# A change to a kernel

A Trainium2 kernel in raw Bass. Each change is traced through the code before it is run; then its result is given, and at the end why.

## The inputs

The reference program's inputs, by name, type and shape:

~~~text
L0_attn_hidden_states: float32 [8, 512, 128]
L0_attn_Wq: float32 [128, 128]
L0_attn_Wk: float32 [128, 128]
L0_attn_Wv: float32 [128, 128]
L0_attn_Wg: float32 [128, 128]
L0_attn_Wo: float32 [128, 128]
L0_attn_lepe_w: float32 [128, 1, 5]
L0_attn_lepe_b: float32 [128]
L0_ffn_shared_gate: float32 [256, 128]
L0_ffn_shared_up: float32 [256, 128]
L0_ffn_shared_down: float32 [128, 256]
L0_ffn_gate_w: float32 [8, 128, 256]
L0_ffn_up_w: float32 [8, 128, 256]
L0_ffn_down_w: float32 [8, 256, 128]
L0_ffn_router_w: float32 [8, 128]
L0_ffn_routing_bias: float32 [8]
~~~

## The kernel

This version passes the check below. Parts that the changes do not touch are left out, as marked.

~~~python
from contextlib import ExitStack
import numpy as np
import concourse.bass as bass
from concourse import mybir
P = 128
ALU = mybir.AluOpType
ACT = mybir.ActivationFunctionType
AX = mybir.AxisListType
F32 = mybir.dt.float32
F32R = mybir.dt.float32r
BF16 = mybir.dt.bfloat16
I32 = mybir.dt.int32
B, S, D = 8, 512, 128
T = S // P
NH, DK = 8, 16
E = 8
I = 256
HALVES = I // P
GU = 2 * I
EW = 2 * GU + I
TAPS = 5
PAD = TAPS // 2
VW = D + 2
EPS = 1e-5
# ... lines 25 to 31 stand in the diff
NG = {l: len(GROUPS[l]) for l in (1, 3)}
XT, XB, HB, YB, GB = 4, 6, 4, 3, 2
YG = 3
def blocks(l, g):
    first, end = GROUPS[l][g]
    return 2 * T * (end - first) + E - 1
def pairs(l, g):
    return (blocks(l, g) + 1) // 2
def group_of(l, b):
    return next(g for g, (first, end) in enumerate(GROUPS[l]) if first <= b < end)
class Plan:
    def __init__(self):
        self.units, self.stage, self.load_at = [], {}, {}
        self.special, self.ready, self.pool = [], {}, 0.0
        st = self.stage
        for b, t in enumerate(STARTS):
            st["ln", 1, b], st["root", 1, b], st["shift", 1, b], st["norm", 1, b] = t, t + 0.2, t + 0.4, t + 0.5
            st["turn", 1, b], st["hi", 1, b], st["lo", 1, b] = t + 0.8, t + 1.0, t + 1.2
            self.router(1, b, t + 1.3)
            self.special += [(t + 2, ("S", 1, b, 0)), (t + 2.1, ("S", 1, b, 1))]
        todo = [(l, g) for l in (1, 3) for g in range(NG[l])]
# ... lines 53 to 60 stand in the diff
                continue
            group = todo[0] if todo else None
            if group in self.ready and k >= self.ready[group] + 1.5:
                l, g = group
                done = sum(1 for u in self.units if u and u[:3] == ("R", l, g))
                self.units.append(("R", l, g, done))
                self.load_at[l, g, done] = max(k - 4, self.ready[group] + 0.1)
                if done + 1 == pairs(l, g):
                    todo.pop(0)
                    self.gather(l, g, k + 3.4)
                    if l == 1:
                        for b in range(*GROUPS[1][g]):
# ... lines 73 to 78 stand in the diff
        g = group_of(l, b)
        if b + 1 == GROUPS[l][g][1]:
            st["clamp", l, g], st["sigmoid", l, g] = t + 0.3, t + 0.4
            st["probs", l, g], st["rank", l, g] = t + 0.6, t + 0.9
            self.scatter(l, g, t + 1.3)
# ... lines 84 to 97 stand in the diff
                self.pool += PER_DMA
            st["combine", l, b] = self.pool + 0.8
            st["store", b] = self.pool + 1.5
    def norm(self, l, b, t):
        st = self.stage
        st["ln", l, b], st["root", l, b], st["shift", l, b], st["norm", l, b] = t, t + 0.6, t + 1.0, t + 1.1
        st["turn", l, b], st["hi", l, b], st["lo", l, b] = t + 1.5, t + 1.7, t + 1.9
    def before_attention(self, b, t):
        self.norm(2, b, t)
        self.special.append((t + 2.2, ("A", b, "KV")))
    def attention(self, b, which, k):
        st = self.stage
        if which == "KV":
            st["k_tok", b], st["v_tok", b], st["rope", b] = k + 0.6, k + 0.8, k + 1.1
            self.special.append((k + 1, ("A", b, "Q")))
        elif which == "Q":
            st["q_cos", b], st["q_sin", b], st["q_add", b] = k + 0.8, k + 1.1, k + 2.1
            self.special.append((k + 1, ("A", b, "VG")))
        else:
            for name, at in (("vT", 0.8), ("og", 0.9), ("conv0", 1.1), ("tap1", 1.4), ("tap2", 1.8), ("tap3", 2.2),
                             ("tap4", 2.6), ("kv", 1.8), ("mask", 2.1), ("den", 2.4), ("invert", 2.6),
                             ("rden_turn", 2.8), ("rdenT", 3.0), ("num", 2.9), ("spread", 3.2), ("rden_bc", 3.4),
                             ("attend", 3.8), ("gate", 4.0), ("out", 4.5), ("add", 4.8)):
                st[name, b] = k + at
            self.norm(3, b, k + 4.9)
            self.router(3, b, k + 7.0)
            self.special += [(k + 8, ("S", 3, b, 0)), (k + 8.1, ("S", 3, b, 1))]
    def tenth(self, name, *key):
        return int(round(10 * self.stage[(name, *key)]))
def build(nc, x, wq, wqp, wk, wv, wg, wo, lepe_w, lepe_b, sgate, sup, sdown, gate_w, up_w, down_w,
          router, rbias, cos_f, sin_f, cos_t, sin_t, blockmask, headmask, expand, tri, ident_in, earlier,
          block_rows, rising, out):
    plan = Plan()
    units = plan.units
    slot_of = {u: k for k, u in enumerate(units) if u}
    routed = [u for u in units if u and u[0] == "R"]
    nth_routed = {u: n for n, u in enumerate(routed)}
    hidden_units = [u for u in units if u and u[0] in "RS"]
    nth_hidden = {u: n for n, u in enumerate(hidden_units)}
    shared = [u[1:3] for u in units if u and u[0] == "S" and u[3] == 1]
    nth_shared = {lb: n for n, lb in enumerate(shared)}
    nth_unit = {u: n for n, u in enumerate([u for u in units if u])}
    turns = sorted([(l, b) for l in (1, 2, 3) for b in range(B)], key=lambda lb: plan.stage[("turn", *lb)])
    xt_of = {lb: n % XT for n, lb in enumerate(turns)}
    first_slot = int(np.floor(min(plan.stage.values())))
    end_slot = int(np.ceil(max(plan.stage.values()))) + 3
    def last_reader(l, b):
        return ("A", b, "VG") if l == 2 else ("S", l, b, 1)
    with ExitStack() as ctx:
        def sb(name, shape, dt=F32):
            return ctx.enter_context(nc.sbuf_tensor(name, shape, dt))
        def ps(name, shape=(P, 512)):
            return ctx.enter_context(nc.psum_tensor(name, list(shape), F32))
        def sem(name):
            return ctx.enter_context(nc.semaphore(name))
# ... lines 153 to 164 left out
        QQ, KV, VG = slice(0, 2 * D), slice(2 * D, 4 * D), slice(3 * D, 5 * D)
# ... lines 166 to 207 left out
        hs = [sb(f"hs{i}", [P, 512]) for i in range(HB)]
        hT = [sb(f"hT{i}", [P, 512]) for i in range(2)]
        ys = [sb(f"ys{i}", [P, 2, D]) for i in range(YB)]
        yg = [sb(f"yg{i}", [P, 2, T, D]) for i in range(YG)]
        k_rot = sb("k_rot", [P, T, D])
        v_tok = sb("v_tok", [P, T, VW])
        vT = [sb(f"vT{i}", [P, S + 2 * PAD]) for i in range(2)]
        vsum = [sb(f"vsum{i}", [P, 1]) for i in range(2)]
        ogate = [sb(f"ogate{i}", [P, S]) for i in range(2)]
        kv_bd, ks_bd = sb("kv_bd", [P, D]), sb("ks_bd", [P, NH])
        den, rden = sb("den", [P, T * NH]), sb("rden", [P, T * NH])
        rdenT = sb("rdenT", [T * NH, P])
        conv, att, oT, k_tok, ks_, qc, qs, q_rot, rden_bc = [raw[:, n] for n in range(9)]
        k_tok, ks_ = [ap.rearrange("p (t d) -> p t d", t=T) for ap in (k_tok, ks_)]
        room = [max(2 * pairs(l, g) for l in (1, 3) if g < NG[l]) * P for g in range(max(NG.values()))]
        sorted_rows = [nc.dram_tensor(f"x_sorted{g}", [n, D], F32).ap() for g, n in enumerate(room)]
        x_sorted = {(l, g): sorted_rows[g][0:2 * pairs(l, g) * P] for l, g in groups}
        y_sorted = {lg: nc.dram_tensor("y_sorted%d_%d" % lg, [2 * pairs(*lg) * P, D], F32).ap() for lg in groups}
        x_loaded = [sem(f"x_loaded{b}") for b in range(B)]
        shared_loaded, router_loaded, ident_loaded = sem("shared_loaded"), sem("router_loaded"), sem("ident_loaded")
        w_loaded = [sem(f"w_loaded{n}") for n in range(E // 2)]
        attn_loaded, const_loaded = sem("attn_loaded"), sem("const_loaded")
        zero_set, blanked = sem("zero_set"), [sem(f"blanked{g}") for g in range(len(room))]
        router_hi_done, router_lo_done = sem("router_hi_done"), sem("router_lo_done")
        shared_hi_done, shared_lo_done = sem("shared_hi_done"), sem("shared_lo_done")
# ... lines 233 to 239 stand in the diff
        hT_ready, hT_done, y_ready, y_copied = sem("hT_ready"), sem("hT_done"), sem("y_ready"), sem("y_copied")
        shared_ready, updated = sem("shared_ready"), [sem(f"updated{b}") for b in range(B)]
        ln_link = {l: sem(f"ln_link{l}") for l in (1, 2, 3)}
        rstd_done = {l: sem(f"rstd_done{l}") for l in (1, 2, 3)}
        shift_done = {l: sem(f"shift_done{l}") for l in (1, 2, 3)}
        xn_done = {l: sem(f"xn_done{l}") for l in (1, 2, 3)}
        xnT_ready = {l: sem(f"xnT_ready{l}") for l in (1, 2, 3)}
        xt_hi_done = {l: sem(f"xt_hi_done{l}") for l in (1, 2, 3)}
        xt_lo_done = {l: sem(f"xt_lo_done{l}") for l in (1, 2, 3)}
        logits_ready = {l: sem(f"logits_ready{l}") for l in (1, 3)}
        bias_link = {l: sem(f"bias_link{l}") for l in (1, 3)}
        logits_read = {l: sem(f"logits_read{l}") for l in (1, 3)}
        clamped = {l: sem(f"clamped{l}") for l in (1, 3)}
        sig_done = {l: sem(f"sig_done{l}") for l in (1, 3)}
        route_link = {l: sem(f"route_link{l}") for l in (1, 3)}
        chosen_done = {l: sem(f"chosen_done{l}") for l in (1, 3)}
        weigh_link = {l: sem(f"weigh_link{l}") for l in (1, 3)}
        counts_ready = {l: sem(f"counts_ready{l}") for l in (1, 3)}
        counts_read = {l: sem(f"counts_read{l}") for l in (1, 3)}
        place_link = {l: sem(f"place_link{l}") for l in (1, 3)}
        places_done = {l: sem(f"places_done{l}") for l in (1, 3)}
        offsets_done = {l: sem(f"offsets_done{l}") for l in (1, 3)}
        scattered = {lg: sem("scattered%d_%d" % lg) for lg in groups}
        gathered = [sem(f"gathered{b}") for b in range(B)]
# ... lines 264 to 269 left out
        conv0_done, conv_link, num_ready, att_done = sem("conv0_done"), sem("conv_link"), sem("num_ready"), sem("att_done")
        o_sum_done, oT_done, proj_ready = sem("o_sum_done"), sem("oT_done"), sem("proj_ready")
        stored = sem("stored")
        def wait(eng, s, value):
            if value > 0:
                eng.wait_ge(s, value)
        def update(l, b, step):
            early = plan.tenth("combine", l, b) < 10 * (slot_of["S", l, b, 1] + 2) + 2
            order = (("first", "second", "shared") if early else ("shared", "first", "second"))
            if step == "attention":
                return 4
            return (0 if l == 1 else 4) + order.index(step) + 1
        def freed(k):
            u = units[k]
            if u is None:
                return None
            if u[0] == "R":
                return (y_copied, nth_routed[u] + 1), (h_done, nth_hidden[u] + 1)
            if u[0] == "S":
                return (h_done, nth_hidden[u] + 1), (h_done, nth_hidden[u] + 1)
            b = u[1]
            return {"Q": ((q_cos_done, b + 1), (q_sin_done, b + 1)), "VG": ((vT_done, b + 1), (og_done, b + 1)),
                    "KV": ((v_tok_done, b + 1), (v_tok_done, b + 1))}[u[2]]
        def place(*items):
            at = {}
# ... lines 295 to 300 stand in the diff
            for tenth in range(10 * first_slot, 10 * end_slot):
                if tenth % 10 in fixed:
                    fixed[tenth % 10](tenth // 10)
                for piece in at.get(tenth, ()):
                    piece()
        block = ctx.enter_context(nc.Block())
        aw_raw, router_raw = raw_attn[:, 0:NA * D], raw_attn[:, NA * D:]
        @block.sync
        def _(sp):
            def load_x(b):
                sp.dma_start(X[:, b], x[b].rearrange("(t p) d -> p t d", p=P)).then_inc(x_loaded[b], 16)
            def load_pair(u):
                def piece():
                    _, l, g, n = u
                    r = nth_routed[u]
                    if n == 0:
                        sp.wait_ge(scattered[l, g], 16 * 2 * tiles[l, g])
                    wait(sp, xbt_ready, r - XB + 1)
                    sp.dma_start(xb[r % XB][:], x_sorted[l, g][2 * n * P:2 * (n + 1) * P].rearrange("(j p) d -> p j d", p=P)
                                 ).then_inc(xb_loaded[r % XB], 16)
                return piece
            def store_pair(k):
                u = unit_at(k - 2)
                if not u or u[0] != "R":
                    return
                _, l, g, n = u
# ... lines 327 to 368 left out
            for o, src in enumerate((wq, wqp, wk, wv, wg)):
# ... lines 370 to 377 left out
            items = [(int(round(10 * plan.load_at[u[1:]])), load_pair(u)) for u in routed]
            items += [(plan.tenth("store", b), store_out(b)) for b in range(B)]
            run(place(*items), {3: store_pair})
            sp.wait_ge(stored, 16 * B)
        @block.tensor
        def _(pe):
            held = {}
            def take(bank, done, value):
                if bank in held:
                    pe.wait_ge(*held[bank])
                held[bank] = (done, value)
# ... lines 389 to 393 left out
            def find_experts(k):
# ... lines 395 to 397 left out
                _, l, g, n = u
# ... lines 399 to 402 left out
                _, expert[nth_routed[u]] = nc.values_load_multi_w_load_instructions(
                    offsets[l, g][0:1, 2 * n:2 * n + 2], engines=[mybir.EngineType.PE], min_val=0, max_val=(E - 1) * EW)
            def pair_turn(k):
# ... lines 406 to 408 left out
                _, l, g, n = u
                r = nth_routed[u]
                pe.wait_ge(xb_loaded[r % XB], 16 * (r // XB + 1))
                wait(pe, xbt_lo_done, r)
                for j in range(2):
                    mm = pe.transpose(xt_ps[:, j * P:(j + 1) * P], xb[r % XB][:, j], ident[:])
                mm.then_inc(xbt_ready, 1)
            def front(k, j):
# ... lines 417 to 419 left out
                before = next((freed(i) for i in range(k - 2, -1, -2) if units[i]), None)
                bank = gu[k % 2]
                if before:
                    pe.wait_ge(*before[j])
                if u[0] == "R":
# ... lines 425 to 427 left out
                    hi = w_flat[:, bass.ds(v, GU)].bitcast(F32R)
                    lo = w_flat[:, bass.ds(v + GU, GU)].bitcast(F32R)
                    pe.matmul(bank[:, j], xbt_hi[r % 2][:, at], hi, start=True, stop=False)
                    pe.matmul(bank[:, j], xbt_lo[r % 2][:, at], hi, start=False, stop=False)
                    mm = pe.matmul(bank[:, j], xbt_hi[r % 2][:, at], lo, start=False, stop=True)
                elif u[0] == "S":
                    _, l, b, half = u
                    pe.wait_ge(xt_lo_done[l], b + 1)
                    if l == 1 and b == 0:
                        pe.wait_ge(shared_lo_done, 1)
                    at = slice(j * I + half * P, j * I + half * P + P)
                    mm = product3(bank[:, j], sw_hi[:, at], sw_lo[:, at], xt_hi[xt_of[l, b]][:], xt_lo[xt_of[l, b]][:],
                                  True, True)
                else:
                    _, b, which = u
                    pe.wait_ge(xt_lo_done[2], b + 1)
                    if b == 0:
                        pe.wait_ge(attn_lo_done, 1)
                    m_hi, m_lo = xt_hi[xt_of[2, b]], xt_lo[xt_of[2, b]]
                    if which == "KV":
                        for t in (2 * j, 2 * j + 1):
                            at = slice(t * P, (t + 1) * P)
                            mm = product3(bank[:, j, (t % 2) * 2 * D:(t % 2 + 1) * 2 * D], m_hi[:, at], m_lo[:, at],
                                          aw_hi[:, KV], aw_lo[:, KV], True, True)
                    else:
# ... lines 453 to 460 stand in the diff
                    return
                pe.wait_ge(h_done, nth_hidden[u] + 1)
                take("ht", hT_done, nth_routed[u] + 1)
                for q in range(4):
                    mm = pe.transpose(ht_ps[:, q * P:(q + 1) * P], hs[nth_hidden[u] % HB][:, q * P:(q + 1) * P], ident[:])
                mm.then_inc(hT_ready, 1)
            def down(k):
                u = unit_at(k - 2)
                if not u or u[0] == "A" or (u[0] == "S" and u[3] == 0):
                    return
                if u[0] == "R":
                    r = nth_routed[u]
                    pe.wait_ge(hT_done, r + 1)
                    bank = gu[k % 2][:, 0]
                    for j in range(2):
                        for half in range(HALVES):
                            at = (2 * j + half) * P
                            mm = pe.matmul(bank[:, j * D:(j + 1) * D], hT[r % 2][:, at:at + P],
                                           w_flat[:, bass.ds(expert[r][j] + 2 * GU + half * D, D)],
                                           start=half == 0, stop=half == 1)
                    mm.then_inc(y_ready, 1)
                else:
                    _, l, b, _ = u
                    n = nth_hidden[u]
                    pe.wait_ge(h_done, n + 1)
                    take("ht", updated[b], update(l, b, "shared"))
                    for t in range(T):
                        for half in range(HALVES):
                            m = nth_hidden["S", l, b, half]
                            mm = pe.matmul(ht_ps[:, t * D:(t + 1) * D], hs[m % HB][:, t * P:(t + 1) * P],
                                           swd[:, half * D:(half + 1) * D], start=half == 0, stop=half == 1)
                    mm.then_inc(shared_ready, 1)
            def xn_turn(l, b):
                def piece():
                    pe.wait_ge(xn_done[l], b + 1)
                    take("m1", xt_lo_done[l], b + 1)
                    for t in range(T):
                        mm = pe.transpose(m1[:, t * P:(t + 1) * P], xn[:, b, t], ident[:])
                    mm.then_inc(xnT_ready[l], 1)
                return piece
            def logits(l, b):
                def piece():
                    pe.wait_ge(xt_lo_done[l], b + 1)
                    take("m0", logits_read[l], b + 1)
                    hi, lo = xt_hi[xt_of[l, b]], xt_lo[xt_of[l, b]]
                    for t in range(T):
# ... lines 507 to 509 left out
                        mm = pe.matmul(m0[:, 2 * t * E:(2 * t + 1) * E], lo[:, at], router_cut[:, 0], start=False, stop=True)
                    mm.then_inc(logits_ready[l], 1)
                return piece
            def count(l, g):
                def piece():
# ... lines 515 to 521 left out
                    for t in range(n):
                        mm = pe.matmul(m0[:, (t + 1) * E:(n + 1) * E].rearrange("p (t e) -> p t e", e=E), ones_bf[:],
                                       c[:, t:t + 1, :].to_broadcast([P, n - t, E]), start=False, stop=t == n - 1)
                    mm.then_inc(counts_ready[l], 1)
                return piece
            def kv(b):
                def piece():
# ... lines 529 to 531 left out
                    for t in range(T):
                        mm = pe.matmul(m0[:, 0:VW], k_rot[:, t, :], v_tok[:, t, :], start=t == 0, stop=t == T - 1)
                    mm.then_inc(kv_ready, 1)
                return piece
            def denominators(b):
                def piece():
# ... lines 538 to 540 left out
                    for t in range(T):
                        mm = pe.matmul(m1[:, t * NH:(t + 1) * NH], q_rot[:, t * P:(t + 1) * P], ks_bd[:],
                                       start=True, stop=True)
                    mm.then_inc(den_ready, 1)
                return piece
            def rden_turn(b):
# ... lines 547 to 551 left out
            def spread(b):
                def piece():
                    pe.wait_ge(rdenT_done, b + 1)
                    take("m1", rbc_done, b + 1)
                    for t in range(T):
                        mm = pe.matmul(m1[:, t * P:(t + 1) * P], expd[:, t, :], rdenT[:], start=True, stop=True)
                    mm.then_inc(rbc_ready, 1)
# ... lines 559 to 566 left out
            def out_project(b):
                def piece():
                    pe.wait_ge(oT_done, b + 1)
                    take("m0", updated[b], 4)
                    for t in range(T):
                        mm = pe.matmul(m0[:, t * D:(t + 1) * D], oT[:, t * P:(t + 1) * P], wo_sb[:],
                                       start=True, stop=True)
                    mm.then_inc(proj_ready, 1)
# ... lines 575 to 578 left out
            items = [(plan.tenth("turn", l, b), xn_turn(l, b)) for l, b in turns]
            items += [(plan.tenth("logits", l, b), logits(l, b)) for l in (1, 3) for b in range(B)]
            items += [(plan.tenth("count", l, g), count(l, g)) for l, g in groups]
            for name, make in (("kv", kv), ("den", denominators), ("rden_turn", rden_turn), ("num", numerators),
                               ("spread", spread), ("out", out_project)):
                items += [(plan.tenth(name, b), make(b)) for b in range(B)]
            run(place(*items), {0: down, 3: lambda k: front(k, 1), 5: hidden_turn, 6: pair_turn, 7: lambda k: front(k, 0),
                                8: find_experts})
        @block.scalar
        def _(act):
            def copy(dst, src, ready, value, done, *free):
                def piece():
                    act.wait_ge(ready, value)
                    for s, n in free:
                        wait(act, s, n)
                    nc.scalar.activation(dst, src, ACT.Copy).then_inc(done, 1)
                return piece
            def y_copy(k):
# ... lines 597 to 601 left out
                wait(act, y_stored[r % YB], 16 * (r // YB))
                nc.scalar.activation(ys[r % YB][:].rearrange("p j d -> p (j d)"), gu[k % 2][:, 0, 0:2 * D],
                                     ACT.Copy).then_inc(y_copied, 1)
            def pair_hi(k):
# ... lines 606 to 610 left out
                if r >= 2:
                    act.wait_ge(gu_ready, nth_unit[routed[r - 2]] + 1)
                nc.scalar.activation(xbt_hi[r % 2][:], xt_ps[:, 0:2 * P], ACT.Copy).then_inc(xbt_hi_done, 1)
            def silu(k):
                u = unit_at(k)
                if not u or u[0] == "A":
                    return
                n = nth_hidden[u]
                act.wait_ge(gu_ready, nth_unit[u] + 1)
                wait(act, h_done, n - GB + 1)
# ... lines 621 to 624 left out
                nc.scalar.activation(dst, src, ACT.Silu).then_inc(silu_done, 1)
            def hT_copy(k):
# ... lines 627 to 631 left out
                wait(act, y_ready, r - 1)
                nc.scalar.activation(hT[r % 2][:], ht_ps[:], ACT.Copy).then_inc(hT_done, 1)
            def round_xn(l, b):
                n = turns.index((l, b))
                free = ()
                if n >= XT:
                    free = ((gu_ready, nth_unit[last_reader(*turns[n - XT])] + 1),)
                return copy(xt_hi[xt_of[l, b]][:], m1[:], xnT_ready[l], b + 1, xt_hi_done[l], *free)
            def normalize(l, b):
                def piece():
# ... lines 642 to 647 left out
                    for t in range(T):
                        ins = nc.scalar.activation(xn[:, b, t], X[:, b, t], ACT.Identity, bias=shifts[:, l, b % 2, t:t + 1],
# ... lines 650 to 659 left out
            def tokens(b, which):
                u = ("A", b, "KV")
                src = gu[slot_of[u] % 2][:].rearrange("p j (t w d) -> p (j t) w d", t=2, w=2)
                if which == 0:
                    return copy(k_tok, src[:, :, 0], gu_ready, nth_unit[u] + 1, k_copied, (k_link, 2 * b),
                                (w_lo_done, E))
                return copy(v_tok[:, :, 0:D], src[:, :, 1], gu_ready, nth_unit[u] + 1, v_tok_done, (kv_ready, b), (pads_set, 1))
            def values_T(b):
                def piece():
                    u = ("A", b, "VG")
                    act.wait_ge(gu_ready, nth_unit[u] + 1)
                    wait(act, conv_link, 4 * (b - 1))
                    wait(act, att_done, b - 1)
# ... lines 673 to 676 left out
            def out_gate(b):
                u = ("A", b, "VG")
                return copy(ogate[b % 2][:], gu[slot_of[u] % 2][:, 1], gu_ready, nth_unit[u] + 1, og_done, (oT_done, b - 1))
            def first_tap(b):
                def piece():
                    act.wait_ge(vT_done, b + 1)
                    wait(act, o_sum_done, b)
                    if b == 0:
                        act.wait_ge(const_loaded, 160)
                    nc.scalar.activation(conv, vT[b % 2][:, 0:S], ACT.Identity, bias=tap_bias[:, 0:1],
# ... lines 687 to 699 left out
            items = [(1 + 3 * e, cut_weights(e)) for e in range(E)]
            items += [(130, copy(aw_hi[:], aw_raw, attn_loaded, 80, attn_hi_done))]
            items += [(plan.tenth("norm", l, b), normalize(l, b)) for l, b in turns]
            items += [(plan.tenth("hi", l, b), round_xn(l, b)) for l, b in turns]
            items += [(plan.tenth("sigmoid", l, g), sigmoids(l, g)) for l, g in groups]
            for b in range(B):
                items += [(plan.tenth("k_tok", b), tokens(b, 0)), (plan.tenth("v_tok", b), tokens(b, 1)),
                          (plan.tenth("vT", b), values_T(b)), (plan.tenth("og", b), out_gate(b)),
                          (plan.tenth("conv0", b), first_tap(b)),
                          (plan.tenth("rdenT", b), copy(rdenT[:], m0[0:T * NH, 0:P], rdenT_ready, b + 1, rdenT_done, (rbc_ready, b))),
                          (plan.tenth("rden_bc", b), copy(rden_bc, m1[:], rbc_ready, b + 1, rbc_done, (att_done, b), (shared_lo_done, 1)))]
            run(place(*items), {2: y_copy, 6: hT_copy, 7: pair_hi, 9: silu})
        @block.gpsimd
        def _(pool):
# ... lines 714 to 716 left out
            def table(ap, a, b):
                return ap[:].rearrange("p t (o d) -> p t o d", o=1)[:, :, :, a:b].to_broadcast([P, T, NH, b - a])
            def rope(b):
                def cos_part():
                    pool.wait_ge(k_copied, b + 1)
                    wait(pool, kv_ready, b)
                    nc.gpsimd.tensor_tensor(heads(k_rot[:], 0, DK), heads(k_tok, 0, DK), table(cost, 0, DK), ALU.mult)
                def sin_part():
                    nc.gpsimd.tensor_tensor(heads(ks_, 0, half), heads(k_tok, half, DK), table(sint, 0, half),
                                            ALU.mult).then_inc(k_link, 1)
                    nc.gpsimd.tensor_tensor(heads(ks_, half, DK), heads(k_tok, 0, half), table(sint, half, DK),
                                            ALU.mult).then_inc(k_link, 1)
                def add_parts():
                    pool.wait_ge(k_link, 2 * b + 2)
                    nc.gpsimd.tensor_tensor(k_rot[:], k_rot[:], ks_, ALU.add).then_inc(k_rot_done, 1)
                return cos_part, sin_part, add_parts
            def add_q(b):
                def piece():
                    pool.wait_ge(q_cos_done, b + 1)
                    pool.wait_ge(q_sin_done, b + 1)
                    wait(pool, num_ready, b)
                    nc.gpsimd.tensor_tensor(q_rot, qc, qs, ALU.add).then_inc(q_rot_done, 1)
                return piece
            def root(l, b):
                def piece():
# ... lines 742 to 749 stand in the diff
                    pool.wait_ge(xn_done[l], b + 1)
                    pool.wait_ge(places_done[l], g + 1)
                    if n == 0 and l == 1:
                        pool.wait_ge(blanked[g], 16 * -(-room[g] // (2 * T * D)))
                    if n == 0 and l == 3 and g < NG[1]:
                        pool.wait_ge(xbt_ready, nth_routed["R", 1, g, pairs(1, g) - 1] + 1)
                    nc.gpsimd.indirect_dma_start(
                        x_sorted[l, g], bass.IndirectOffsetOnAxis(places[l, g][:, k, t:t + 1], 0),
                        xn[:, b, t % T], None).then_inc(scattered[l, g], 16)
                return piece
            def gather(l, b, n):
                def piece():
                    g = group_of(l, b)
                    first = GROUPS[l][g][0]
                    k, t = n // T, n % T
                    slot = b % YG
                    if n == 0:
                        r = nth_routed["R", l, g, pairs(l, g) - 1]
                        for i in range(YB):
                            pool.wait_ge(y_stored[i], 16 * ((r - i) // YB + 1))
                        old = (l, b - YG) if b >= YG else ((1, max(c for c in range(B) if c % YG == slot)) if l == 3 else None)
# ... lines 771 to 776 stand in the diff
                return piece
            nc.gpsimd.memset(yg[1][:], 0.0).then_inc(zero_set, 1)
            nc.gpsimd.memset(minus_half[:], -0.5).then_inc(half_set, 1)
            nc.gpsimd.memset(ones_bf[:], 1.0).then_inc(ones_set, 1)
            nc.gpsimd.memset(vT[0][:], 0.0)
            nc.gpsimd.memset(vT[1][:], 0.0)
            nc.gpsimd.memset(v_tok[:], 1.0).then_inc(pads_set, 1)
            pool.wait_ge(half_set, 1)
            def cut_weights(e):
                def piece():
                    pool.wait_ge(w_hi_done, e + 1)
                    nc.gpsimd.tensor_tensor(w[:, e, GU:2 * GU].bitcast(F32R), raw[:, e], w[:, e, 0:GU],
                                            ALU.subtract).then_inc(w_lo_done, 1)
                return piece
            items = [(2 + 3 * e, cut_weights(e)) for e in range(E)]
            items += [(plan.tenth("root", l, b), root(l, b)) for l, b in turns]
            for l, g in groups:
                items += [(plan.tenth("scatter", l, g, n), scatter(l, g, n)) for n in range(2 * tiles[l, g])]
            for b in range(B):
                items += [(plan.tenth("gather", l, b, n), gather(l, b, n)) for l in (1, 3) for n in range(2 * T)]
                items += [(plan.tenth("rope", b), rope(b)), (plan.tenth("q_add", b), add_q(b))]
            run(place(*items), {})
        @block.vector
        def _(dve):
            v = nc.vector
# ... lines 802 to 813 left out
            def pair_lo(k):
# ... lines 815 to 819 left out
                if r >= 2:
                    dve.wait_ge(gu_ready, nth_unit[routed[r - 2]] + 1)
                v.tensor_tensor(xbt_lo[r % 2][:], xt_ps[:, 0:2 * P], xbt_hi[r % 2][:].bitcast(F32),
                                ALU.subtract).then_inc(xbt_lo_done, 1)
            def hidden(k):
                u = unit_at(k)
                if not u or u[0] == "A":
                    return
                n = nth_hidden[u]
                dve.wait_ge(silu_done, n + 1)
# ... lines 830 to 835 left out
                if u[0] == "R":
                    v.tensor_tensor(hs[n % HB][:].rearrange("p (j i) -> p j i", j=2),
                                    gs[n % GB][:].rearrange("p (j i) -> p j i", j=2), gu[k % 2][:, :, I:GU],
                                    ALU.mult).then_inc(h_done, 1)
                else:
                    v.tensor_tensor(hs[n % HB][:], gs[n % GB][:], gu[k % 2][:, 1], ALU.mult).then_inc(h_done, 1)
            def flat(ap):
                return ap.rearrange("p t d -> p (t d)")
            def add_shared(k):
# ... lines 845 to 847 left out
                _, l, b, _ = u
                dve.wait_ge(shared_ready, nth_shared[l, b] + 1)
                wait(dve, updated[b], update(l, b, "shared") - 1)
                v.scalar_tensor_tensor(out=flat(X[:, b]), in0=ht_ps[:], scalar=0.5, in1=flat(X[:, b]),
                                       op0=ALU.mult, op1=ALU.add).then_inc(updated[b], 1)
            def combine(l, b):
                def part(k, step):
                    def piece():
# ... lines 856 to 858 left out
                        wait(dve, updated[b], update(l, b, step) - 1)
                        at = (b - GROUPS[l][group_of(l, b)][0]) * T
                        for t in range(T):
                            ins = v.scalar_tensor_tensor(out=X[:, b, t], in0=yg[b % YG][:, k, t],
                                                         scalar=wsel[l, group_of(l, b)][:, k, at + t:at + t + 1], in1=X[:, b, t],
                                                         op0=ALU.mult, op1=ALU.add)
# ... lines 865 to 867 left out
            def ln(l, b):
# ... lines 869 to 882 left out
                moments = (link(partial), link(aggregate),
                           link(lambda: v.tensor_scalar(ve[:, l, b % 2], m[:, :, 1], EPS, None, ALU.add)))
# ... lines 885 to 889 left out
            def cut_xn(l, b):
                def piece():
# ... lines 892 to 894 left out
                    if n >= XT:
                        dve.wait_ge(gu_ready, nth_unit[last_reader(*turns[n - XT])] + 1)
                    v.tensor_tensor(xt_lo[i][:], m1[:], xt_hi[i][:].bitcast(F32), ALU.subtract).then_inc(xt_lo_done[l], 1)
                return piece
            def biased(l, b):
                def piece():
# ... lines 901 to 905 left out
                    v.tensor_tensor(rows, halves[:, :, 0],
                                    rbias_sb[:].rearrange("p (o e) -> p o e", o=1).to_broadcast([P, T, E]),
                                    ALU.add).then_inc(bias_link[l], 1)
                    dve.wait_ge(bias_link[l], b + 1)
                    v.tensor_tensor(rows, rows, halves[:, :, 1], ALU.add).then_inc(logits_read[l], 1)
                return piece
            def route(l, g):
                link = chain(route_link[l], g * ROUTE_LINKS)
                n, end = tiles[l, g], GROUPS[l][g][1]
                p, oh, top = pr[:, 0:n], onehot[l, g][:], m_top[:, :, 0:n]
                def spread(ap):
                    return ap.rearrange("p (t o) -> p t o", o=1).to_broadcast([P, n, E])
                first_wins = rising_sb[:].rearrange("p (o e) -> p o e", o=1).to_broadcast([P, n, E])
                def clamp():
                    dve.wait_ge(logits_read[l], end)
# ... lines 921 to 925 left out
                def branches():
                    dve.wait_ge(sig_done[l], g + 1)
                    v.tensor_tensor(pt[:, 0, 0:n], pt[:, 0, 0:n], pt[:, 2, 0:n], ALU.mult)
                    return v.tensor_scalar(pt[:, 1, 0:n], pt[:, 1, 0:n], 0.5, 0.5, ALU.mult, ALU.add)
# ... lines 930 to 934 left out
                def best(k, src):
                    return (link(lambda: v.tensor_reduce(top[:, k], src, AX.X, ALU.max)),
                            link(lambda: v.tensor_tensor(found[:, 0:n], src, spread(top[:, k]), ALU.is_equal)),
                            link(lambda: v.tensor_tensor(found[:, 0:n], found[:, 0:n], first_wins, ALU.mult)),
                            link(lambda: v.tensor_reduce(lead[:, 0:n], found[:, 0:n], AX.X, ALU.max)),
                            link(lambda: v.tensor_tensor(oh[:, k], first_wins, spread(lead[:, 0:n]), ALU.is_equal)))
                probs = (link(inverse), link(branches), link(branch_of),
                         link(lambda: v.tensor_tensor(p, pt[:, 0, 0:n], pt[:, 1, 0:n], ALU.add)))
                ranks = (*best(0, p),
                         link(lambda: v.scalar_tensor_tensor(out=rest[:, 0:n], in0=oh[:, 0], scalar=-4.0, in1=p,
                                                             op0=ALU.mult, op1=ALU.add)),
                         *best(1, rest[:, 0:n]))
                assert len(link.made) == ROUTE_LINKS
                def choose():
                    dve.wait_ge(route_link[l], (g + 1) * ROUTE_LINKS)
                    v.memset(chosen[l, g][:, n], 0.0)
                    v.tensor_tensor(chosen[l, g][:, 0:n], oh[:, 0], oh[:, 1], ALU.add).then_inc(chosen_done[l], 1)
                wlink = chain(weigh_link[l], g * 3)
                weights = (wlink(lambda: v.tensor_tensor(psum2[:, 0:n], top[:, 0], top[:, 1], ALU.add)),
# ... lines 954 to 959 left out
            def positions(l, g):
                n, nb = tiles[l, g], 2 * pairs(l, g)
                link = chain(place_link[l], g * PLACE_LINKS)
                count = m0[:, 0:(n + 1) * E].rearrange("p (t e) -> p t e", e=E)
                earlier_experts = tri_sb[:]
                def up_to_block():
                    dve.wait_ge(counts_ready[l], g + 1)
                    return v.tensor_scalar(padded[:], count[:, n], float(P - 1), None, ALU.add)
                def based():
                    dve.wait_ge(place_link[l], g * PLACE_LINKS + 4)
                    v.tensor_tensor(place_f[:, 0:n], count[:, 0:n],
                                    base[:].rearrange("p (o e) -> p o e", o=1).to_broadcast([P, n, E]),
                                    ALU.add).then_inc(counts_read[l], 1)
# ... lines 973 to 977 left out
                def reduce():
                    return v.tensor_reduce(spot_f[:, :, 0:n], sel_f[:, :, 0:n], AX.X, ALU.add)
# ... lines 980 to 982 left out
                spots = (link(up_to_block),
# ... lines 984 to 988 left out
                         link(lambda: v.tensor_reduce(base[:], prod[:], AX.X, ALU.add)),
# ... lines 990 to 994 left out
                def offset():
                    dve.wait_ge(place_link[l], (g + 1) * PLACE_LINKS)
                    v.tensor_scalar(offsets[l, g][:], nexp[:, 0:nb], -1.0, float(EW), ALU.add,
                                    ALU.mult).then_inc(offsets_done[l], 1)
                experts = (link(reach), link(lambda: v.tensor_reduce(nexp[:, 0:nb], reached[:, 0:nb], AX.X, ALU.add)), offset)
                assert len(link.made) == PLACE_LINKS
                return spots, experts
            def q_part(b, j, table, dst, done):
                def piece():
                    u = ("A", b, "Q")
                    dve.wait_ge(gu_ready, nth_unit[u] + 1)
                    wait(dve, q_rot_done, b)
# ... lines 1007 to 1009 left out
                    v.tensor_tensor(dst, gu[slot_of[u] % 2][:, j], table[:], ALU.mult).then_inc(done, 1)
                return piece
            def add_tap(b, j):
                def piece():
# ... lines 1014 to 1017 left out
                    v.scalar_tensor_tensor(out=conv, in0=vT[b % 2][:, j:j + S], scalar=taps[:, j:j + 1], in1=conv,
                                           op0=ALU.mult, op1=ALU.add).then_inc(conv_link, 1)
                return piece
            def mask_kv(b):
                def piece():
                    dve.wait_ge(kv_ready, b + 1)
                    wait(dve, num_ready, b)
# ... lines 1025 to 1027 left out
            def invert(b):
                def piece():
                    dve.wait_ge(den_ready, b + 1)
                    v.tensor_scalar(den[:], m1[:, 0:T * NH], float(S), None, ALU.add).then_inc(den_link, 1)
                    dve.wait_ge(den_link, b + 1)
                    wait(dve, rdenT_ready, b)
                    v.reciprocal(rden[:], den[:]).then_inc(rden_done, 1)
                return piece
            def attend(b):
                def piece():
# ... lines 1038 to 1040 left out
                    wait(dve, oT_done, b)
                    v.scalar_tensor_tensor(out=att, in0=m0[:], scalar=vsum[b % 2][:, 0:1], in1=rden_bc,
                                           op0=ALU.add, op1=ALU.mult).then_inc(att_done, 1)
                return piece
            def apply_gate(b):
                def piece():
                    dve.wait_ge(att_done, b + 1)
                    dve.wait_ge(conv_link, 4 * b + 4)
                    v.tensor_tensor(att, att, conv, ALU.add).then_inc(o_sum_done, 1)
                    dve.wait_ge(o_sum_done, b + 1)
                    dve.wait_ge(og_done, b + 1)
                    wait(dve, proj_ready, b)
                    v.tensor_tensor(oT, att, ogate[b % 2][:], ALU.mult).then_inc(oT_done, 1)
                return piece
            def add_attention(b):
                def piece():
                    dve.wait_ge(proj_ready, b + 1)
                    dve.wait_ge(updated[b], 3)
                    v.tensor_tensor(flat(X[:, b]), m0[:], flat(X[:, b]), ALU.add).then_inc(updated[b], 1)
# ... lines 1060 to 1071 left out
            items = [(-22, cut_shared), (135, cut_attn), (-21, consts)]
            for l, b in turns:
                moments, shift = ln(l, b)
                items += [(plan.tenth("ln", l, b), moments), (plan.tenth("shift", l, b), shift),
                          (plan.tenth("lo", l, b), cut_xn(l, b))]
            for l, g in groups:
                clamp, probs, ranks, weights = route(l, g)
                spots, experts = positions(l, g)
                items += [(plan.tenth("clamp", l, g), clamp), (plan.tenth("probs", l, g), probs),
                          (plan.tenth("rank", l, g), ranks), (plan.tenth("place", l, g), spots),
                          (plan.tenth("table", l, g), experts), (plan.tenth("weigh", l, g), weights)]
                for b in range(*GROUPS[l][g]):
                    items += [(plan.tenth("bias", l, b), biased(l, b)), (plan.tenth("combine", l, b), combine(l, b))]
            for b in range(B):
                items += [(plan.tenth("q_cos", b), q_part(b, 0, cosf, qc, q_cos_done)),
                          (plan.tenth("q_sin", b), q_part(b, 1, sinf, qs, q_sin_done))]
                items += [(plan.tenth(f"tap{j}", b), add_tap(b, j)) for j in range(1, TAPS)]
                items += [(plan.tenth("mask", b), mask_kv(b)), (plan.tenth("invert", b), invert(b)),
                          (plan.tenth("attend", b), attend(b)), (plan.tenth("gate", b), apply_gate(b)),
                          (plan.tenth("add", b), add_attention(b))]
            run(place(*items), {2: add_shared, 8: pair_lo, 9: hidden})
    return nc
def shape_constants():
    f = np.float32
    inv = (f(1.0) / f(10000.0) ** (np.arange(0, DK, 2, dtype=f) / f(DK))).astype(f)
    freq = np.arange(S, dtype=f)[:, None] * inv[None, :]
    emb = np.concatenate([freq, freq], axis=-1)
    cos, sin = np.cos(emb).astype(f), np.sin(emb).astype(f)
    sin[:, :DK // 2] *= f(-1.0)
    head = np.arange(D) // DK
    scale = f(DK ** -0.5)
    expand = np.zeros((T * NH, T, D), f)
# ... lines 1104 to 1106 left out
    return {
        "cos_f": np.ascontiguousarray(np.tile(cos, (1, NH)).T), "sin_f": np.ascontiguousarray(np.tile(sin, (1, NH)).T),
        "cos_t": cos, "sin_t": sin,
        "blockmask": (head[:, None] == head[None, :]).astype(f) * scale,
        "headmask": (head[:, None] == np.arange(NH)[None, :]).astype(f) * scale,
        "expand": expand,
        "tri": (np.arange(E)[None, :] < np.arange(E)[:, None]).astype(f).reshape(1, E * E),
        "ident_in": np.eye(P, dtype=f),
        "earlier": np.triu(np.ones((P, P), f), 1),
        "rising": np.arange(E, 0, -1, dtype=f).reshape(1, E),
        "block_rows": (np.arange(64, dtype=f) * f(P)).reshape(1, 64),
    }
def kernel(**inputs):
    import concourse.bacc as bacc
    from concourse.bass_utils import run_bass_kernel_spmd
    a = {n: np.asarray(v) for n, v in inputs.items()}
# ... lines 1123 to 1135 left out
    for name, array in arrays.items():
        named[f"{name}_dram"] = np.ascontiguousarray(array)
# ... lines 1138 to 1142 left out
~~~

## The check

Each version is built for the chip and then run in the instruction-level simulator with its race detector on. The run must end, and the outputs must be finite and agree with the reference within bounds. A version can fail by a data race, a semaphore race, a deadlock, NaN or inf, wrong values, a read of memory that it has not written, or a refusal by the build. The simulator fills memory that was never written with NaN and refuses most reads of bytes that still belong to an earlier tile.

## Change 1, to the kernel above

~~~diff
--- before.py
+++ after.py
@@ -25,7 +25,7 @@
 LN_LINKS = 3
 ROUTE_LINKS = 15
 PLACE_LINKS = 8
-PER_DMA = 0.4
+PER_DMA = 0.5
 STARTS = (-2.6, -2.2, 3.0, 4.0, 11.0, 13.0, 22.0, 24.0)
 NA = 5
 GROUPS = {1: ((0, 2), (2, 4), (4, 6), (6, 8)), 3: ((0, 2), (2, 4), (4, 6), (6, 8))}
@@ -53,8 +53,9 @@
         while todo or self.special:
             k = len(self.units)
             self.special.sort()
-            if self.special and self.special[0][0] <= k:
-                u = self.special.pop(0)[1]
+            due = next((n for n, (t, u) in enumerate(self.special) if t <= k and not self.clash(u, k)), None)
+            if due is not None:
+                u = self.special.pop(due)[1]
                 self.units.append(u)
                 if u[0] == "A":
                     self.attention(u[1], u[2], k)
@@ -73,6 +74,25 @@
                             self.before_attention(b, st["combine", 1, b] + 0.6)
                 continue
             self.units.append(None)
+    HELD = (("logits", "bias", 0), ("count", "place", 0), ("kv", "mask", 0), ("rden_turn", "rdenT", 0),
+            ("num", "attend", 0), ("out", "add", 0), ("turn", "lo", 1), ("den", "invert", 1), ("spread", "rden_bc", 1))
+    def clash(self, u, k):
+        if u[0] != "A" or u[2] != "KV":
+            return False
+        if any(v[0] == "A" and v[2] != "KV" for _, v in self.special):
+            return True
+        other = Plan.__new__(Plan)
+        other.stage, other.special, other.ready, other.pool = {}, [], {}, 1000.0
+        for n, which in enumerate(("KV", "Q", "VG")):
+            other.attention(u[1], which, k + n)
+        def spans(stage):
+            for start, end, bank in self.HELD:
+                for key, t in stage.items():
+                    if key[0] == start and t < 900:
+                        yield bank, t - 0.05, stage[(end, *key[1:])] + 0.15
+        mine = list(spans(other.stage))
+        return any(bank == held and t < till and since < end
+                   for bank, t, end in mine for held, since, till in spans(self.stage))
     def router(self, l, b, t):
         st = self.stage
         st["logits", l, b], st["bias", l, b] = t, t + 0.2
@@ -84,14 +104,17 @@
     def scatter(self, l, g, t):
         st = self.stage
         st["count", l, g], st["place", l, g], st["table", l, g], st["weigh", l, g] = t, t + 0.2, t + 0.5, t + 0.8
-        self.pool = max(t + 0.6, self.pool)
+        self.pool = self.half_slot(max(t + 0.6, self.pool))
         for n in range(2 * T * (GROUPS[l][g][1] - GROUPS[l][g][0])):
             st["scatter", l, g, n] = self.pool
             self.pool += PER_DMA
         self.ready[l, g] = self.pool + 0.5
+    @staticmethod
+    def half_slot(t):
+        return np.ceil(2 * t - 0.2) / 2 + 0.1
     def gather(self, l, g, t):
         st = self.stage
-        self.pool = max(t, self.pool)
+        self.pool = self.half_slot(max(t, self.pool))
         for b in range(*GROUPS[l][g]):
             for n in range(2 * T):
                 st["gather", l, b, n] = self.pool
@@ -233,7 +256,7 @@
         w_hi_done, w_lo_done = sem("w_hi_done"), sem("w_lo_done")
         attn_hi_done, attn_lo_done = sem("attn_hi_done"), sem("attn_lo_done")
         earlier_done, half_set, ones_set, pads_set = sem("earlier_done"), sem("half_set"), sem("ones_set"), sem("pads_set")
-        gu_ready, silu_done, h_done = sem("gu_ready"), sem("silu_done"), sem("h_done")
+        half_ready, gu_ready, silu_done, h_done = sem("half_ready"), sem("gu_ready"), sem("silu_done"), sem("h_done")
         xb_loaded = [sem(f"xb_loaded{i}") for i in range(XB)]
         y_stored = [sem(f"y_stored{i}") for i in range(YB)]
         xbt_ready, xbt_hi_done, xbt_lo_done = sem("xbt_ready"), sem("xbt_hi_done"), sem("xbt_lo_done")
@@ -295,6 +318,8 @@
             for tenth, pieces in sorted(items, key=lambda item: item[0]):
                 at.setdefault(tenth, []).extend(pieces if isinstance(pieces, tuple) else (pieces,))
             return at
+        def nth_before(k):
+            return sum(1 for u in units[:max(k, 0)] if u)
         def unit_at(k):
             return units[k] if 0 <= k < len(units) else None
         def run(at, fixed):
@@ -453,8 +478,7 @@
                         base_col = (QQ if which == "Q" else VG).start
                         at = slice(base_col + j * D, base_col + (j + 1) * D)
                         mm = product3(bank[:, j], aw_hi[:, at], aw_lo[:, at], m_hi[:], m_lo[:], True, True)
-                if j == 0:
-                    mm.then_inc(gu_ready, 1)
+                mm.then_inc(gu_ready if j == 0 else half_ready, 1)
             def hidden_turn(k):
                 u = unit_at(k - 1)
                 if not u or u[0] != "R":
@@ -742,8 +766,16 @@
                     pool.wait_ge(ln_link[l], (b + 1) * LN_LINKS)
                     nc.gpsimd.tensor_tensor(rstd[:, l, b % 2], ve[:, l, b % 2], minus_half[:], ALU.pow).then_inc(rstd_done[l], 1)
                 return piece
+            def pace(tenth):
+                done = nth_before(tenth // 10)
+                if tenth % 10 < 5:
+                    wait(pool, half_ready, done)
+                else:
+                    wait(pool, gu_ready, done)
             def scatter(l, g, n):
                 def piece():
+                    if (l, g) != (1, 0):
+                        pace(plan.tenth("scatter", l, g, n))
                     first = GROUPS[l][g][0]
                     t, k = n // 2, n % 2
                     b = first + t // T
@@ -771,6 +803,7 @@
                         if old:
                             pool.wait_ge(updated[old[1]], update(*old, "second"))
                     at = (b - first) * T + t
+                    pace(plan.tenth("gather", l, b, n))
                     nc.gpsimd.indirect_dma_start(
                         yg[slot][:, k, t], None, y_sorted[l, g],
                         bass.IndirectOffsetOnAxis(places[l, g][:, k, at:at + 1], 0)).then_inc(gathered[b], 16)
~~~

### Trace

1. Hunks in order.
- `PER_DMA` goes from 0.4 to 0.5: plan times only.
- The unit loop takes the first due special that does not `clash`: slot order of A and S units.
- `HELD` and `clash` are new: they read `stage`, and concern banks m0 and m1.
- `half_slot` rounds the start of scatter and gather runs to .1 or .6.
- A new semaphore `half_ready`, and a host helper `nth_before`.
- `front` now increments `gu_ready` for j=0 and `half_ready` for j=1.
- `pace` adds Pool waits before each scatter except group (1,0), and before each gather.

2. Does each unit bump each semaphore exactly once? `run` calls `front(k, 1)` at tenth 3 and `front(k, 0)` at tenth 7, both on PE. Every branch (R, S, A) assigns `mm` before `mm.then_inc(gu_ready if j == 0 else half_ready, 1)`. `gu_ready` keeps its old count, because j=0 still increments it once. `half_ready` has one incrementing engine and one waiting engine, and is never cleared. The Trainium skill states that matmuls complete in program order, so value n means exactly the first n units. There is no semaphore race here.

3. Can `pace` wait for a count that never comes, or comes too late? `done = nth_before(tenth // 10)` counts non-None units in slots 0..k-1. A DMA at tenth 466 waits `gu_ready` for slots up to 45, whose j=0 front is at tenth 457. A DMA at tenth 461 would wait `half_ready` for slot 45, from tenth 453. After the last slot the slice saturates at the total, which PE reaches. So the waited front always lies earlier in plan time. A cycle would need that front to depend on a later Pool item. R fronts need scatters that end at least 2 slots earlier (`k >= self.ready[group] + 1.5`, with ready 0.5 past the run). KV needs `xt_lo_done[2]`, which follows combine, planned 0.8 past the last gather's interval. k_rot (KV+1.1) precedes kv (VG+1.8), and q_add (Q+2.1 = VG+1.1) precedes den (VG+2.4). No backward edge appears.

4. Is the planner itself sound as Python? `other = Plan.__new__(Plan)` gets stage, special, ready and pool. `attention` uses stage and special, `norm` uses stage, and the printed `router` and `scatter` use stage, pool and ready. `units` is not touched by the printed lines. In `spans`, each start key has its end key written by the same routine: turn/lo, logits/bias, count/place, kv/mask. `self.special.sort()` compares "A" with "S", or integers, so no mixed types meet. A refused KV cannot spin for ever: every pass appends a unit or None, so k passes the held spans, and Q and VG are never refused.

5. What happens if the plan puts two users of m0 in crossing order? `take` makes PE wait for the previous consumer. If num (bank m0) were followed by logits whose bias precedes attend on DVE, DVE would wait for logits, while PE waits for `att_done`: a deadlock. So plan times decide correctness here and must be run by hand.

6. Groups of layer 1: scatter (1,0) starts at half_slot(1.0)=1.1, ends 9.1, ready 9.6, so R starts at slot 12. Later scatters run 9.1..17.1, 17.1..25.1 and 27.6..35.6. S units take 13 to 16 and 24 to 27; R(1,0) ends at slot 31. Gather starts at 35.6; combine is at 40.4 and 44.4. Turn(2,0) is 42.5, KV0 is due 43.2; turn(2,1) is 46.5, KV1 is due 47.2. R(1,1) fills 32..43; its gather starts 46.6, so turn(2,2) is 53.5 and turn(2,3) is 57.5.

7. Attention 0 takes 44, 45, 46. Its m1 users are den 48.4, spread 49.2 and turn(3,0) 52.4 to 52.8; none meets 46.5 or 53.5. KV1 at 48 would put den at 52.4, on turn(3,0): refused. At 49 den 53.4 overlaps turn(2,2): refused. At 50 it is accepted, with VG at 52.

8. Middle trip: KV2 at 56 gives VG 58, kv 59.8 with mask 60.1, beside count(3,0) 60.3 with place 60.5, and rden_turn 60.8. The margins touch at 60.25, where float rounding may decide; in tenths the order is 598, 601, 603, 605, 608, which does not cross. KV3 is refused at 59, 60 (den 64.4 against turn(3,2)) and 61 (kv 64.8 against logits 65), and accepted at 62.

9. Late trip: turn(2,6) is 97.5 and turn(2,7) is 101.5. KV4 goes at 90, KV5 at 98, KV6 at 104, KV7 at 110.

10. `clash` assumes Q at k+1 and VG at k+2. Could an older S push Q back? S times are VG+8 and VG+8.1. When KV3 was refused at 60 and 61, S(3,1) was taken in those slots, so none was left at 62. At slot 100 both VG5 and S(3,4) carry 100, and "A" sorts before "S". KV6 and KV7 likewise find their S pairs already drained. The assumption holds throughout. Turns placed after an acceptance lie some ten slots past the last R, beyond the running attention's m1 users.

11. Do reused buffers still have their readers behind them? The xt ring: turn index 20, (2,7), needs VG4 at 92; index 21, (3,5), needs VG5 at 100, before 106.6; index 23, (3,7), needs S(3,4,1) at 102. For yg, b=3 gathers from 50.6 and needs combine (1,0) at 40.4; layer 3 gathers come after combine (1,7) at 99.4. x_sorted: scatter (3,0) at 61.1 waits for R(1,0)'s last turn at 30.6. All these are also held by printed waits, so time shifts move stalls, not data.

12. Space: one more semaphore. The printed ones and a generous allowance for the unseen lines stay under the 256 on the core, of which some are reserved. No tensor is added, and no operand changes.

13. Weighing: the only real hazard is a deadlock from crossed bank holders or from `pace`; the hand-run plan crosses nowhere. The riskiest new access is the paced gather, closed by `done = nth_before(tenth // 10)`, which names only fronts of earlier slots. Unseen waits in the left-out lines remain as residual doubt. The forecast is a pass.

Verdict before the run: it passes the check (chance of passing: 86 in 100).

### Result

The version passed the check. It also gave the right result on a Trainium2 chip.

## Why change 1 passed

A near version deadlocked:

~~~text
DeadlockException: Deadlock detected!
simulate(): machine quiescent with 11 timeline(s) still parked — deadlock:
  Core 0: PE waits for ACT, ACT waits for PE.
  Core 0: PE is stuck at I-6443 (EventSemaphore, just before kernel.py:413): v_tok_done (Sem233) is 6 and must be >= 7. ACT I-11493 (Activation, kernel.py:616) would add 1, but comes 1 instruction after I-11492, where ACT is stuck; 1 more instruction would add to it.
  Core 0: ACT is stuck at I-11492 (EventSemaphore, just before kernel.py:616): kv_ready (Sem235) is 5 and must be >= 6. PE I-6556 (Matmult, kernel.py:555) would add 1, but comes 71 instructions after I-6443, where PE is stuck; 2 more instructions would add to it.
[cut]
~~~

From that version to this one:

~~~diff
--- before.py
+++ after.py
@@ -80,4 +80,6 @@
         if u[0] != "A" or u[2] != "KV":
             return False
+        if any(v[0] == "A" and v[2] != "KV" for _, v in self.special):
+            return True
         other = Plan.__new__(Plan)
         other.stage, other.special, other.ready, other.pool = {}, [], {}, 1000.0
~~~

The danger is a KV taken between an earlier batch's KV and its VG. The added guard in `clash`, `if any(v[0] == "A" and v[2] != "KV" for _, v in self.special): return True`, refuses it.

At slot 99, KV6 is due at 98.2 and sorts before Q5, due at 99. The bank test would let KV6 in: `stage` does not yet hold batch 5's later steps, and the hand plan shows no held bank in its way. KV6 at 99 moves VG5, and with it `kv(5)` at VG5+1.8, behind the front of slot 101.

That front reuses the `gu` bank of slot 99. `freed` gives it `v_tok_done` >= 7. The v_tok copy of batch 6 carries `(kv_ready, b)`, so it needs 6, the increment of `kv(5)`. The message shows both: PE stuck at `v_tok_done` 6 of 7, ACT stuck at `kv_ready` 5 of 6, and the Matmult that would add 1 comes 71 instructions after PE's stop. The slot numbers are a hand plan, not run, so slots 99 and 101 are likely.

The rule comes from the code's waits: `v_tok` has one buffer, and PE and ACT each meet their waits in the order the plan gives their pieces. With the guard, Q5 and VG5 take 99 and 100, and KV6 follows them.

The trace in hindsight. The pass is right, but the deciding line is missing from the reasons. Step 10 comes nearest: "Could an older S push Q back?" It tests S only; the rival was KV6, due 98.2, against Q5, due 99. Its conclusion holds because of the guard, which no step names. Step 1 is false where it says of `HELD` and `clash` that "they read `stage`, and concern banks m0 and m1": the guard in `clash` reads `self.special` and does not concern banks m0 and m1.

Step 13 is false: "the only real hazard is a deadlock from crossed bank holders or from `pace`". The near version deadlocked on `v_tok_done` and `kv_ready`, through the `gu` bank's `freed` wait.

The plan numbers of steps 6 to 9 recount correctly. Step 8's touch at 60.25 was left to rounding; KV6 at 104 has the same touch, at 108.25, unremarked. The pass settles both as harmless, and the doubt over unseen waits. Step 12's total rests partly on unseen lines.

To carry over. When a static planner is allowed to pick queue items out of order, check each pair of batches that share a single buffer: where the next batch's producer waits for the earlier batch's last consumer, the engine that runs that consumer must not meet a wait for the producer first. A conflict test that reads only already planned stages does not see steps still pending.
